# A change to a kernel

A Trainium2 kernel in Tile for eight cores. Each change is traced through the code before it is run; then its result is given, and at the end why.

## The inputs

From the reference program:

~~~python
kernel_name = 'mk_early_fusion_d1_tok_img1024_r4_4831ce'
~~~

The reference program's inputs, by name, type and shape, before any split over the cores:

~~~text
x: bfloat16 [16, 3, 96, 96]
txt: bfloat16 [16, 32, 256]
L0_tok_cls_token: bfloat16 [1, 1, 256]
L0_tok_cls_pos_embedding: bfloat16 [1, 1, 256]
L0_tok_ln1_g: bfloat16 [768]
L0_tok_ln1_b: bfloat16 [768]
L0_tok_W: bfloat16 [768, 256]
L0_tok_bias: bfloat16 [256]
L0_tok_ln2_g: bfloat16 [256]
L0_tok_ln2_b: bfloat16 [256]
L0_attn_wq: bfloat16 [256, 256]
L0_attn_wk: bfloat16 [256, 256]
L0_attn_wv: bfloat16 [256, 256]
L0_ffn_shared_up: bfloat16 [1, 256, 1024]
L0_ffn_shared_down: bfloat16 [1, 1024, 256]
L0_ffn_routed_up: bfloat16 [8, 256, 1024]
L0_ffn_routed_down: bfloat16 [8, 1024, 256]
L0_ffn_router_w: bfloat16 [256, 8]
~~~

## The kernel

This version passes the check below.

~~~python
import numpy as np
import ml_dtypes
from concourse import mybir
from concourse.libnrt import PhysicalAddress
from concourse.replica_groups import get_dma_mask_from_physical, logical_to_physical_core_id
BF = mybir.dt.bfloat16
F32 = mybir.dt.float32
F16 = mybir.dt.float16
ALU = mybir.AluOpType
ACT = mybir.ActivationFunctionType
AX = mybir.AxisListType
EPS = 1e-5
NP_, NT = 72, 66
NTOK = NP_ + NT
def input_shard_spec():
    s = ("core_a", "core_b", "hbm")
    return {"x": (s, None, None, None), "txt": (s, None, None)}
def _consts():
    bf = ml_dtypes.bfloat16
    ppos = np.tile(np.arange(1, 37), 2)
    tpos = np.concatenate([np.tile(np.arange(37, 69), 2), [0, 0]])
    pos = np.concatenate([ppos, tpos]).astype(np.float32)
    i = np.arange(128, dtype=np.float32)
    theta = np.power(np.float32(10000.0), -2.0 * (i - 1.0) / 256).astype(np.float32)
    ang = (pos[:, None] * theta[None, :]).astype(np.float32)
    cos, sin = np.cos(ang).T, np.sin(ang).T
    rope = (np.stack([cos, sin, -sin], 1) / 4.0).reshape(128, 414)
    yy, xx = np.meshgrid(np.arange(6), np.arange(6), indexing="ij")
    omega = np.arange(64, dtype=np.float32) / np.float32(63)
    omega = (1.0 / np.power(np.float32(10000.0), omega)).astype(np.float32)
    y = yy.reshape(-1)[:, None].astype(np.float32) * omega[None]
    x = xx.reshape(-1)[:, None].astype(np.float32) * omega[None]
    pe = np.concatenate([np.sin(x), np.cos(x), np.sin(y), np.cos(y)], 1).astype(np.float32)
    pe2 = np.concatenate([pe, pe], 0)
    pb = np.repeat([0, 1], 36)
    tb = np.concatenate([np.repeat([0, 1], 32), [0, 1]])
    bat = np.concatenate([pb, tb])
    cbb = np.zeros((72, 276), np.float32)
    for r in range(72):
        cbb[r, pb[r] * 69 + ppos[r]] = 1
    for r in range(66):
        cbb[r, 138 + tb[r] * 69 + tpos[r]] = 1
    return rope.astype(np.float16), pe2, cbb.astype(bf)
def kernel(tc, ins, outs):
    nc = tc.nc
    out = outs[0]
    rope_c, pe_c, cbb_c = _consts()
    rope_d = nc.inline_tensor(rope_c, name="ropec")
    pe_d = nc.inline_tensor(pe_c, name="pec")
    cbb_d = nc.inline_tensor(cbb_c, name="cbbc")
    V, S, G, T = nc.vector, nc.scalar, nc.gpsimd, nc.tensor
    with tc.sbuf_pool(name="sb", bufs=1) as sb, tc.sbuf_pool(name="hid", bufs=5) as hp, \
            tc.psum_pool(name="ps", bufs=5) as ps, tc.psum_pool(name="pacc", bufs=1) as pacc:
        def bank(name, dt=F32):
            return ps.tile([128, 512 if dt == F32 else 1024], dt, name=name, tag="bank")
        with tc.manual_schedule():
            S.preload_act_table_set("abs_reciprocal_sqrt_and_small")
            xs = sb.tile([48, 2, 6, 96], BF, name="xs")
            wsb = sb.tile([48, 16, 256], BF, name="wsb")
            idb = sb.tile([128, 128], BF, name="idb")
            sel = sb.tile([16, 80], BF, name="sel")
            cbb = sb.tile([72, 276], BF, name="cbb")
            cf = sb.tile([128, 414], F16, name="cf")
            pe = sb.tile([NP_, 256], F32, name="pe")
            g16 = sb.tile([16, 48], BF, name="g16")
            b16 = sb.tile([16, 48], BF, name="b16")
            tin = sb.tile([NT, 256], BF, name="tin")
            tps = sb.tile([NT, 256], BF, name="tps")
            brow = sb.tile([98, 256], BF, name="brow")
            V.memset(brow[96:98], 0.0)
            wq = sb.tile([128, 2, 256], BF, name="wq")
            wk = sb.tile([128, 2, 256], BF, name="wk")
            wv = sb.tile([128, 2, 256], BF, name="wv")
            g2 = sb.tile([NP_, 256], BF, name="g2")
            b2 = sb.tile([NP_, 256], BF, name="b2")
            rwb = sb.tile([128, 2, 8], BF, name="rwb")
            lrow = sb.tile([98, 72], F16, name="lrow")
            x = ins["x"]
            wview = ins["L0_tok_W"].rearrange("(ph pw c) d -> c ph pw d", ph=16, pw=16, c=3)
            def ldx(e, b, c):
                e.dma_start(out=xs[c * 16:c * 16 + 16, b], in_=x[b, c].rearrange("(hp ph) w -> ph hp w", ph=16))
            def ldw(e, c):
                e.dma_start(out=wsb[c * 16:c * 16 + 16], in_=wview[c])
            SP = nc.sync
            def row1(ap):
                return ap.rearrange("(a d) -> a d", a=1)
            dum = sb.tile([128, 512], BF, name="dum")
            V.memset(dum[:], 0.0)
            SP.dma_start(out=g16[:], in_=ins["L0_tok_ln1_g"].rearrange("(p f) -> p f", p=16))
            V.memset(sel[:], 0.0)
            G.affine_select(out=sel[:], in_=sel[:], compare_op=ALU.not_equal, fill=1.0, base=32, pattern=[[-1, 80]], channel_multiplier=1)
            ldx(G, 1, 2)
            G.dma_start(out=b16[:], in_=ins["L0_tok_ln1_b"].rearrange("(p f) -> p f", p=16))
            ldw(G, 2)
            for b, c in ((0, 0), (0, 1), (0, 2), (1, 0), (1, 1)):
                ldx(SP, b, c)
            ldw(SP, 0)
            ldw(SP, 1)
            SP.dma_start(out=tin[0:64], in_=ins["txt"].rearrange("b t d -> (b t) d"))
            G.dma_start(out=tin[64:66], in_=ins["L0_tok_cls_token"].rearrange("a b d -> (a b) d").to_broadcast([2, 256]))
            G.dma_start(out=tps[64:66], in_=ins["L0_tok_cls_pos_embedding"].rearrange("a b d -> (a b) d").to_broadcast([2, 256]))
            G.memset(idb[:], 0.0)
            G.affine_select(out=idb[:], in_=idb[:], compare_op=ALU.not_equal, fill=1.0, base=0, pattern=[[-1, 128]], channel_multiplier=1)
            G.memset(lrow[:], 0.0)
            G.tensor_copy(out=lrow[0:72], in_=idb[0:72, 0:72])
            G.dma_start(out=brow[97:98], in_=row1(ins["L0_tok_bias"]))
            SP.dma_start(out=wq[:], in_=ins["L0_attn_wq"].rearrange("(p r) i -> p r i", r=2))
            SP.dma_start(out=wk[:], in_=ins["L0_attn_wk"].rearrange("(p r) i -> p r i", r=2))
            SP.dma_start(out=wv[:], in_=ins["L0_attn_wv"].rearrange("(r p) i -> p r i", r=2))
            SP.dma_start(out=g2[:], in_=row1(ins["L0_tok_ln2_g"]).to_broadcast([NP_, 256]))
            SP.dma_start(out=pe[:], in_=pe_d[:])
            SP.dma_start(out=b2[:], in_=row1(ins["L0_tok_ln2_b"]).to_broadcast([NP_, 256]))
            SP.dma_start(out=cf[:], in_=rope_d[:])
            SP.dma_start(out=rwb[:], in_=ins["L0_ffn_router_w"].rearrange("(c p) e -> p c e", p=128))
            SP.dma_start(out=cbb[:], in_=cbb_d[:])
            ups, dns = [], []
            srcs = [(ins["L0_ffn_shared_up"], ins["L0_ffn_shared_down"], 0)]
            srcs += [(ins["L0_ffn_routed_up"], ins["L0_ffn_routed_down"], e) for e in range(8)]
            for i, (u, d, e) in enumerate(srcs):
                tu = sb.tile([128, 2, 1024], BF, name=f"u{i}")
                SP.dma_start(out=tu[:], in_=u[e].rearrange("(c p) f -> p c f", p=128))
                td = sb.tile([128, 8, 256], BF, name=f"d{i}")
                SP.dma_start(out=td[:], in_=d[e].rearrange("(p c) d -> p c d", c=8))
                ups.append(tu)
                dns.append(td)
            ones = sb.tile([128, 98], BF, name="ones")
            V.memset(ones[:], 1.0)
            onef = sb.tile([98, 1], F32, name="onef")
            V.memset(onef[:], 1.0)
            eps_t = sb.tile([128, 1], F32, name="eps_t")
            V.memset(eps_t[:], EPS)
            mab = sb.tile([98, 2], F32, name="mab")
            V.memset(mab[96:98, 0:1], 0.0)
            V.memset(mab[96:97, 0:1], -1.0 / 768)
            V.memset(mab[96:98, 1:2], 1.0)
            V.memset(mab[96:97, 1:2], 0.0)
            xg = sb.tile([48, 16, 98], F16, name="xg")
            V.memset(xg[:, :, 72:96], 0.0)
            y = [pacc.tile([128, 512], F32, name=f"y{dc}") for dc in range(2)]
            pfin = pacc.tile([128, 512], F32, name="pfin")
            def warm(k, src=None, n=128):
                a = dum if src is None else src
                for _ in range(k):
                    T.matmul(pfin[:, 0:n], lhsT=a[:, 0:128], rhs=a[:, 0:n], start=True, stop=True)
            warm(5, None, 512)
            pgb = bank("pgb")
            gbs = sb.tile([48, 16], BF, name="gbs")
            xv = xs[:].rearrange("p b h (w q) -> p (b h w) q", q=16)
            xsq = sb.tile([48, 72, 16], BF, name="xsq")
            pst = bank("pst")
            ps2 = bank("ps2")
            R = slice(96, 98)
            h = {}
            h["T"] = sb.tile([NT, 257], F32, name="hT")
            def sel_gb(v, src):
                for c in range(3):
                    T.matmul(pgb[:48, v * 16:v * 16 + 16], lhsT=sel[:, 32 - c * 16:80 - c * 16],
                             rhs=src[:].rearrange("p (w c) -> p w c", c=3)[:, :, c], start=(c == 0), stop=(c == 2))
            row = sb.tile([98, 6, 72], F32, name="row")
            erow = sb.tile([98, 72], F32, name="erow")
            sel_gb(0, g16)
            V.tensor_copy(out=gbs[:], in_=pgb[:48, 0:16])
            V.tensor_copy(out=xg[:, :, 96], in_=gbs[:])
            warm(2, None, 512)
            warm(1, None, 256)
            for b in range(2):
                bs = slice(b * 36, b * 36 + 36)
                V.tensor_tensor(out=xg[:, :, bs].rearrange("p q n -> p n q"), in0=xv[:, bs, :],
                                in1=gbs[:].unsqueeze(1).to_broadcast([48, 36, 16]), op=ALU.mult)
                S.activation(out=xsq[:, bs, :], in_=xv[:, bs, :], func=ACT.Square)
            for q in range(16):
                T.matmul(pst[R, 0:72], lhsT=ones[:48, 0:2], rhs=xv[:, :, q], start=(q == 0), stop=(q == 15))
            sel_gb(1, b16)
            for q in range(16):
                T.matmul(ps2[R, 0:72], lhsT=ones[:48, 0:2], rhs=xsq[:, :, q], start=(q == 0), stop=(q == 15))
            S.activation(out=row[R, 1], in_=pst[R, 0:72], func=ACT.Square, scale=1.0 / 768)
            V.tensor_copy(out=xg[:, :, 97], in_=pgb[:48, 16:32])
            V.scalar_tensor_tensor(out=row[R, 2], in0=ps2[R, 0:72], scalar=1.0 / 768, in1=row[R, 1], op0=ALU.mult, op1=ALU.subtract)
            V.tensor_scalar(out=row[R, 0], in0=pst[R, 0:72], scalar1=mab[R, 0:1], scalar2=None, op0=ALU.mult)
            S.activation(out=row[R, 3], in_=row[R, 2], func=ACT.Abs_reciprocal_sqrt, bias=eps_t[R], scale=1.0)
            S.copy(out=h["T"][0:64, 0:256], in_=tin[0:64])
            badd = sb.tile([NP_, 256], F32, name="badd")
            G.tensor_tensor(out=badd[:], in0=b2[:], in1=pe[:], op=ALU.add)
            idf = sb.tile([128, 128], F32, name="idf")
            G.tensor_copy(out=idf[:], in_=idb[:])
            nidf = sb.tile([72, 72], F32, name="nidf")
            G.tensor_scalar(out=nidf[:], in0=idb[:72, :72], scalar1=-1.0 / 256, scalar2=None, op0=ALU.mult)
            permf = sb.tile([72, 276], F32, name="permf")
            G.tensor_copy(out=permf[:], in_=cbb[:])
            rw = sb.tile([128, 2, 8], F32, name="rw")
            G.tensor_copy(out=rw[:], in_=rwb[:])
            resb = sb.tile([69, 2, 256], F32, name="resb")
            h["P"] = sb.tile([NP_, 257], F32, name="hP")
            G.memset(h["T"][:, 256:257], 1.0)
            rope = cf[:, 0:414].rearrange("p (s n) -> p s n", s=3)
            rqk = sb.tile([128, 4, 2, 69], F16, name="rqk")
            vb_ = sb.tile([69, 2, 257], F16, name="vb_")
            V.memset(vb_[:, :, 256:257], 1.0)
            aTb = sb.tile([128, 2, 2, 69], F16, name="aTb")
            def bn(src, n, name):
                st = sb.tile([128, 6], F32, name="st_" + name)
                V.bn_stats(out=st[:n], in_=src)
                return st
            def ag(st, n, out_):
                V.bn_aggr(out=out_, in_=st[:n])
            def rst(n, name, var, bias=None, scale=1.0):
                r = sb.tile([128, 1], F32, name="rs_" + name)
                S.activation(out=r[:n], in_=var, func=ACT.Abs_reciprocal_sqrt,
                             bias=(eps_t[:n] if bias is None else bias), scale=scale)
                return r
            def var_of(ssq, sm, m2, var):
                V.scalar_tensor_tensor(out=m2, in0=sm, scalar=1.0 / 65536, in1=sm, op0=ALU.mult, op1=ALU.mult)
                V.scalar_tensor_tensor(out=var, in0=ssq, scalar=1.0 / 256, in1=m2, op0=ALU.mult, op1=ALU.subtract)
            def tr_cen(pt, hx, sm, n):
                for ic in range(2):
                    o = pt[:, ic * n:(ic + 1) * n]
                    T.matmul(o, lhsT=hx[:, ic * 128:(ic + 1) * 128], rhs=idf[:n, :n], start=True, stop=False)
                    T.matmul(o, lhsT=sm.to_broadcast([n, 128]), rhs=nidf[:n, :n], start=False, stop=True)
            def mm_qk(nm_, n, cols):
                pq = bank("pq" + nm_)
                for qk, w in ((0, wT["q"]), (1, wT["k"])):
                    for s, r_ in enumerate((0, 1, 0)):
                        o = (qk * 3 + s) * n
                        for ic in range(2):
                            T.matmul(pq[:, o:o + n], lhsT=w[:, ic, r_, :], rhs=cols(ic), start=(ic == 0), stop=(ic == 1))
                return pq
            def rope_mul(pq, n, tab, nm_, step):
                pqv = pq[:, 0:6 * n].rearrange("p (k s m) -> p k s m", k=2, s=3)
                t = sb.tile([128, 2, 2, n], F16, name=f"t{step}{nm_}")
                if step == 0:
                    V.tensor_tensor(out=t[:], in0=pqv[:, :, 0:2], op=ALU.mult,
                                    in1=tab[:, 0, :].unsqueeze(1).unsqueeze(1).to_broadcast([128, 2, 2, n]))
                else:
                    V.tensor_tensor(out=t[:], in0=pqv[:, :, 1:3], op=ALU.mult,
                                    in1=tab[:, 1:3, :].unsqueeze(1).to_broadcast([128, 2, 2, n]))
                return t[:].rearrange("p k s n -> p (k s) n")
            ptw, wT = {}, {}
            def tr_w(nm, w):
                ptw[nm] = bank("pt" + nm, BF)
                for ic in range(2):
                    for r in range(2):
                        T.transpose(ptw[nm][:, (ic * 2 + r) * 128:(ic * 2 + r + 1) * 128], w[:, r, ic * 128:(ic + 1) * 128], idb)
            def cp_w(nm):
                wT[nm] = sb.tile([128, 2, 2, 128], BF, name="wT" + nm)
                S.copy(out=wT[nm][:].rearrange("p a b c -> p (a b c)"), in_=ptw[nm][:, 0:512])
            ecol = sb.tile([72, 1], F32, name="ecol")
            pA = bank("pA")
            for q in range(16):
                T.matmul(pA[:98, 0:256], lhsT=xg[:, q, :], rhs=wsb[:, q, :], start=(q == 0), stop=(q == 15))
            V.tensor_scalar(out=erow[R], in0=row[R, 2], scalar1=EPS, scalar2=EPS, op0=ALU.add, op1=ALU.mult)
            V.tensor_tensor(out=h["T"][64:66, 0:256], in0=tin[64:66], in1=tps[64:66], op=ALU.add)
            V.scalar_tensor_tensor(out=row[R, 4], in0=row[R, 2], scalar=EPS, in1=row[R, 3], op0=ALU.add, op1=ALU.mult)
            V.scalar_tensor_tensor(out=lrow[R], in0=row[R, 4], scalar=mab[R, 1:2], in1=row[R, 0], op0=ALU.mult, op1=ALU.add)
            mvT = sb.tile([NT, 2], F32, name="mvT")
            ag(bn(h["T"][:, 0:256], NT, "aT"), NT, mvT[:])
            cenT = sb.tile([NT, 256], F16, name="cenT")
            V.tensor_scalar(out=cenT[:], in0=h["T"][:, 0:256], scalar1=mvT[:, 0:1], scalar2=None, op0=ALU.subtract)
            uc = sb.tile([98, 256], F16, name="uc")
            S.copy(out=uc[:], in_=pA[:98, 0:256])
            rsT = rst(NT, "aT", mvT[:, 1:2])
            pU = bank("pU")
            warm(1, None, 512)
            warm(1, None, 128)
            tr_w("q", wq)
            T.matmul(pU[:72, 0:256], lhsT=lrow[R], rhs=brow[R], start=True, stop=False)
            T.matmul(pU[:72, 0:256], lhsT=lrow[:], rhs=uc[:], start=False, stop=True)
            T.matmul(pgb[:72, 256:257], lhsT=erow[96:97, :], rhs=onef[96:97, :], start=True, stop=True)
            yy = pU[:72, 0:256]
            dgT = sb.tile([NT, NT], F16, name="dgT")
            V.tensor_scalar(out=dgT[:], in0=idb[:NT, :NT], scalar1=rsT[:NT], scalar2=None, op0=ALU.mult)
            st2 = bn(yy, 72, "p2")
            V.tensor_copy(out=ecol[:], in_=pgb[:72, 256:257])
            cp_w("q")
            patT = bank("patT")
            for ic in range(2):
                T.matmul(patT[:, ic * NT:(ic + 1) * NT], lhsT=cenT[:, ic * 128:(ic + 1) * 128], rhs=dgT[:], start=True, stop=True)
            tr_w("k", wk)
            pTv = patT[:, 0:2 * NT].rearrange("p (c n) -> p c n", c=2)
            mv2 = sb.tile([72, 2], F32, name="mv2")
            ag(st2, 72, mv2[:])
            cp_w("k")
            rs2 = rst(72, "p2", mv2[:, 1:2], ecol[:])
            zz = sb.tile([NP_, 256], F32, name="zz")
            V.scalar_tensor_tensor(out=zz[:], in0=yy, scalar=mv2[:, 0:1], in1=g2[:], op0=ALU.subtract, op1=ALU.mult)
            for ic in range(2):
                S.copy(out=aTb[:, ic, :, 37:69], in_=pTv[:, ic, 0:64].rearrange("p (b t) -> p b t", b=2))
            S.copy(out=aTb[:, :, :, 0], in_=pTv[:, :, 64:66])
            tr_w("v", wv)
            smP = sb.tile([72, 4], F32, name="smP")
            V.scalar_tensor_tensor(out=h["P"][:, 0:256], in0=zz[:], scalar=rs2[:NP_], in1=badd[:], op0=ALU.mult, op1=ALU.add,
                                   accum_out=smP[:, 0:1])
            warm(2, None, 512)
            aTt = sb.tile([128, 2, NT], F16, name="aTt")
            G.tensor_copy(out=aTt[:, :, 0:64].rearrange("p c (b t) -> p c b t", b=2), in_=aTb[:, :, :, 37:69])
            G.tensor_copy(out=aTt[:, :, 64:66], in_=aTb[:, :, :, 0])
            pqT = mm_qk("T", NT, lambda ic: aTt[:, ic, :])
            sqs = sb.tile([72, 256], BF, name="sqs")
            S.activation(out=sqs[:], in_=h["P"][:, 0:256], func=ACT.Square, accum_out=smP[:, 1:2])
            patP = bank("patP")
            tr_cen(patP, h["P"], smP[:, 0:1], 72)
            t0 = rope_mul(pqT, NT, rope[:, :, 72:138], "T", 0)
            for ic in range(2):
                S.copy(out=aTb[:, ic, :, 1:37], in_=patP[:, ic * 72:(ic + 1) * 72].rearrange("p (b t) -> p b t", b=2))
            var_of(smP[:, 1:2], smP[:, 0:1], smP[:, 2:3], smP[:, 3:4])
            rsP = rst(72, "aP", smP[:, 3:4])
            S.preload_act_table_set("exp_and_others")
            pqP = mm_qk("P", 72, lambda ic: aTb[:, ic, :, 1:37])
            prs = bank("prs")
            T.matmul(prs[:, 0:72], lhsT=rsP[:72].to_broadcast([72, 128]), rhs=idf[:72, :72], start=True, stop=True)
            V.tensor_copy(out=h["P"][:, 256:257], in_=rsP[:72])
            tab = sb.tile([128, 3, 72], F16, name="tab")
            V.tensor_tensor(out=tab[:], in0=rope[:, :, 0:72], in1=prs[:, 0:72].unsqueeze(1).to_broadcast([128, 3, 72]), op=ALU.mult)
            t1 = rope_mul(pqT, NT, rope[:, :, 72:138], "T", 1)
            G.tensor_tensor(out=rqk[:, :, :, 37:69], in0=t0[:, :, 0:64].rearrange("p k (b t) -> p k b t", b=2),
                            in1=t1[:, :, 0:64].rearrange("p k (b t) -> p k b t", b=2), op=ALU.add)
            G.tensor_tensor(out=rqk[:, :, :, 0], in0=t0[:, :, 64:66], in1=t1[:, :, 64:66], op=ALU.add)
            u0 = rope_mul(pqP, 72, tab, "P", 0)
            u1 = rope_mul(pqP, 72, tab, "P", 1)
            V.tensor_tensor(out=rqk[:, :, :, 1:37], in0=u0.rearrange("p k (b t) -> p k b t", b=2),
                            in1=u1.rearrange("p k (b t) -> p k b t", b=2), op=ALU.add)
            hb = sb.tile([69, 2, 257], F32, name="hb")
            for b in range(2):
                o = y[b][:69, 0:257]
                T.matmul(o, lhsT=permf[:72, b * 69:b * 69 + 69], rhs=h["P"][:], start=True, stop=False)
                T.matmul(o, lhsT=permf[:66, 138 + b * 69:207 + b * 69], rhs=h["T"][:], start=False, stop=True)
            cp_w("v")
            pv = bank("pv")
            for b in range(2):
                for ic in range(2):
                    T.matmul(pv[:69, b * 256:(b + 1) * 256], lhsT=aTb[:, ic, b, :], rhs=wT["v"][:, ic].rearrange("p r c -> p (r c)"),
                             start=(ic == 0), stop=(ic == 1))
            for b in range(2):
                S.copy(out=hb[:, b], in_=y[b][:69, 0:257])
            for b in range(2):
                S.activation(out=vb_[:, b, 0:256], in_=pv[:69, b * 256:(b + 1) * 256], func=ACT.Copy, scale=hb[:, b, 256:257])
            pSm = bank("pSm")
            pSt = bank("pSt")
            nm = sb.tile([69, 2], BF, name="nm")
            for b in range(2):
                for s in range(2):
                    T.matmul(pSm[:69, b * 69:b * 69 + 69], lhsT=rqk[:, s, b, :], rhs=rqk[:, 2 + s, b, :], start=(s == 0), stop=(s == 1))
            for b in range(2):
                for s in range(2):
                    T.matmul(pSt[:69, b * 69:b * 69 + 69], lhsT=rqk[:, 2 + s, b, :], rhs=rqk[:, s, b, :],
                             start=(b == 0 and s == 0), stop=False)
            V.tensor_reduce(out=nm[:], in_=pSm[:69, 0:138].rearrange("p (b k) -> p b k", b=2), axis=AX.X, op=ALU.max, negate=True)
            warm(1, None, 512)
            for b in range(2):
                T.matmul(pSt[:69, b * 69:b * 69 + 69], lhsT=nm[:, b:b + 1].to_broadcast([69, 69]), rhs=idb[:69, :69],
                         start=False, stop=(b == 1))
            prT = sb.tile([69, 2, 69], F16, name="prT")
            S.activation(out=prT[:].rearrange("p b q -> p (b q)"), in_=pSt[:69, 0:138], func=ACT.Exp)
            warm(1, None, 512)
            junk = sb.tile([128, 1], F32, name="junk")
            S.preload_act_table_set("abs_reciprocal_sqrt_and_small")
            pR = bank("pR")
            for b in range(2):
                T.matmul(pR[:69, b:b + 1], lhsT=prT[:, b, :], rhs=vb_[:, b, 256:257], start=True, stop=True)
            ri = sb.tile([69, 2], F32, name="ri")
            V.reciprocal(out=ri[:], in_=pR[:69, 0:2])
            pO = [bank("pO0"), bank("pO1")]
            for b in range(2):
                T.matmul(pO[b][:69, 0:256], lhsT=prT[:, b, :], rhs=vb_[:, b, 0:256], start=True, stop=True)
            warm(4, None, 512)
            h1 = sb.tile([69, 2, 256], F32, name="h1")
            sm = sb.tile([69, 6], F32, name="sm")
            vr = sb.tile([69, 2, 2], F32, name="vr")
            sq0 = sb.tile([69, 256], BF, name="sq0")
            ph = [bank("ph0"), bank("ph1")]
            h1t = sb.tile([128, 2, NTOK], F32, name="h1t")
            a2b = sb.tile([128, 2, NTOK], F16, name="a2b")
            for b in range(2):
                V.scalar_tensor_tensor(out=h1[:, b], in0=pO[b][:69, 0:256], scalar=ri[:, b:b + 1], in1=hb[:, b, 0:256],
                                       op0=ALU.mult, op1=ALU.add, accum_out=sm[:, b:b + 1])
            S.activation(out=sq0[:], in_=h1[:, 0], func=ACT.Square, accum_out=sm[:, 2:3])
            for b in range(2):
                tr_cen(ph[b], h1[:, b], sm[:, b:b + 1], 69)
                S.copy(out=h1t[:, :, b * 69:b * 69 + 69], in_=ph[b][:, 0:138].rearrange("p (c t) -> p c t", c=2))
            ag(bn(h1[:, 1], 69, "b1"), 69, vr[:, 1, :])
            var_of(sm[:, 2:3], sm[:, 0:1], sm[:, 3:4], vr[:, 0, 1:2])
            rsb = sb.tile([69, 2], F32, name="rsb")
            S.activation(out=rsb[:], in_=vr[:, :, 1], func=ACT.Abs_reciprocal_sqrt, bias=eps_t[:69], scale=1.0)
            S.activation(out=junk[:69], in_=rsb[:, 0:1], func=ACT.Gelu)
            warm(1, None, 512)
            pl = bank("pl")
            for b in range(2):
                for ic in range(2):
                    T.matmul(pl[:69, b * 8:b * 8 + 8], lhsT=h1t[:, ic, b * 69:b * 69 + 69], rhs=rw[:, ic, :], start=(ic == 0), stop=(ic == 1))
            prb = bank("prb")
            for b in range(2):
                T.matmul(prb[:, b * 69:b * 69 + 69], lhsT=rsb[:, b:b + 1].to_broadcast([69, 128]), rhs=idf[:69, :69], start=True, stop=True)
            V.tensor_tensor(out=a2b[:], in0=h1t[:], in1=prb[:, 0:NTOK].unsqueeze(1).to_broadcast([128, 2, NTOK]), op=ALU.mult)
            mean = sb.tile([69, 2], F32, name="mean")
            G.tensor_scalar(out=mean[:], in0=sm[:, 0:2], scalar1=1.0 / 256, scalar2=None, op0=ALU.mult)
            for b in range(2):
                G.tensor_scalar(out=resb[:, b], in0=h1[:, b], scalar1=mean[:, b:b + 1], scalar2=rsb[:, b:b + 1], op0=ALU.subtract, op1=ALU.mult)
                G.tensor_tensor(out=resb[:, b], in0=resb[:, b], in1=h1[:, b], op=ALU.add)
            gat = sb.tile([69, 2, 8], F16, name="gat")
            def router():
                lg = pl[:69, 0:16].rearrange("p (g e) -> p g e", g=2)
                rhalf = sb.tile([69, 2], F32, name="rhalf")
                V.tensor_scalar(out=rhalf[:], in0=rsb[:], scalar1=0.5, scalar2=None, op0=ALU.mult)
                m8 = sb.tile([69, 2, 8], F32, name="m8")
                for gi in range(2):
                    V.max(out=m8[:, gi, :], in_=lg[:, gi, :])
                wk_ = sb.tile([69, 6, 2, 8], F32, name="wk_")
                dl, th, mg, ex, rc = (wk_[:, i] for i in range(5))
                V.tensor_tensor(out=dl, in0=lg, in1=m8[:, :, 0:1].to_broadcast([69, 2, 8]), op=ALU.subtract)
                for gi in range(2):
                    S.activation(out=th[:, gi, :], in_=dl[:, gi, :], func=ACT.Tanh, scale=rhalf[:, gi:gi + 1])
                V.tensor_tensor(out=mg, in0=lg, in1=m8[:, :, 1:2].to_broadcast([69, 2, 8]), op=ALU.is_ge)
                V.tensor_scalar(out=rc, in0=th, scalar1=-1.0, scalar2=1.0, op0=ALU.mult, op1=ALU.add)
                V.reciprocal(out=rc, in_=rc)
                V.scalar_tensor_tensor(out=ex, in0=th, scalar=1.0, in1=rc, op0=ALU.add, op1=ALU.mult)
                es = sb.tile([69, 2], F32, name="es")
                V.tensor_reduce(out=es[:], in_=ex, axis=AX.X, op=ALU.add)
                V.tensor_tensor(out=ex, in0=ex, in1=mg, op=ALU.mult)
                V.reciprocal(out=es[:], in_=es[:])
                V.tensor_tensor(out=gat[:], in0=ex, in1=es[:].unsqueeze(2).to_broadcast([69, 2, 8]), op=ALU.mult)
            gb = sb.tile([128, 8, NTOK], F16, name="gb")
            def gate_bcast():
                pgt = bank("pgt")
                for b in range(2):
                    T.matmul(pgt[:8, b * 69:b * 69 + 69], lhsT=gat[:, b, :], rhs=idb[:69, :69], start=True, stop=True)
                gT = sb.tile([8, NTOK], F16, name="gT")
                V.tensor_copy(out=gT[:], in_=pgt[:8, 0:NTOK])
                return gT
            def gate_bcast2(gT):
                for e0 in (0, 3, 6):
                    ne = min(3, 8 - e0)
                    pg = bank("pg")
                    for e in range(ne):
                        T.matmul(pg[:, e * NTOK:(e + 1) * NTOK], lhsT=idb[0:8, e0 + e:e0 + e + 1].to_broadcast([8, 128]), rhs=gT[:],
                                 start=True, stop=True)
                    (S.copy if e0 == 3 else V.tensor_copy)(out=gb[:, e0:e0 + ne].rearrange("p a b -> p (a b)"), in_=pg[:, 0:ne * NTOK])
            hids = {}
            def up_chunk(i, f0):
                if f0 == 0:
                    hids[i] = hp.tile([128, 8, NTOK], F16, name="hid")
                nf = min(3, 8 - f0)
                pb = bank("pb")
                for f in range(nf):
                    for ic in range(2):
                        T.matmul(pb[:, f * NTOK:(f + 1) * NTOK], lhsT=ups[i][:, ic, f0 + f:1024:8], rhs=a2b[:, ic, :],
                                 start=(ic == 0), stop=(ic == 1))
                hv = hids[i][:, f0:f0 + nf, :]
                S.activation(out=hv.rearrange("p a b -> p (a b)"), in_=pb[:, 0:nf * NTOK], func=ACT.Gelu)
            def up(i):
                for f0 in (0, 3, 6):
                    up_chunk(i, f0)
            def gate_mul(i):
                for f0 in (0, 3, 6):
                    nf = min(3, 8 - f0)
                    hv = hids[i][:, f0:f0 + nf, :]
                    V.tensor_tensor(out=hv, in0=hv, in1=gb[:, i - 1, :].unsqueeze(1).to_broadcast([128, nf, NTOK]), op=ALU.mult)
            def down(i):
                for dc in range(2):
                    for f in range(8):
                        T.matmul(y[dc][:, 0:NTOK], lhsT=dns[i][:, f, dc * 128:(dc + 1) * 128], rhs=hids[i][:, f, :],
                                 start=(i == 0 and f == 0), stop=False)
            LAST = (6, 7, 8)
            yl = {}
            def down_last(b, dc, i):
                dst = y[dc][:, 0:69] if b == 0 else yl[dc][:, 0:69]
                for f in range(8):
                    T.matmul(dst, lhsT=dns[i][:, f, dc * 128:(dc + 1) * 128], rhs=hids[i][:, f, b * 69:b * 69 + 69],
                             start=(b == 1 and i == LAST[0] and f == 0), stop=(i == LAST[-1] and f == 7))
            up_chunk(0, 0)
            router()
            up_chunk(0, 3)
            up_chunk(0, 6)
            up(1)
            up(2)
            gT = gate_bcast()
            down(0)
            gate_bcast2(gT)
            up(3)
            for i in range(1, 6):
                gate_mul(i)
                down(i)
                if i + 3 <= 7:
                    up(i + 3)
                if i == 4:
                    up(8)
            for i in LAST:
                gate_mul(i)
            ysb = sb.tile([128, 2, NTOK], F16, name="ysb")
            ylb = sb.tile([128, 2, 69], F16, name="ylb")
            fin = [sb.tile([69, 256], BF, name=f"fin{b}") for b in range(2)]
            every = [sb.tile([69, 8, 256], BF, name=f"every{b}") for b in range(2)]
            pf = {}
            for b in range(2):
                G.memset(every[b][:], 0.0)
            def tr_out(b, dc, src, first, last):
                T.matmul(pf[b][:69, dc * 128:dc * 128 + 128], lhsT=src, rhs=idb[:], start=first, stop=last)
            def add_out(b, dc):
                cs = slice(dc * 128, dc * 128 + 128)
                V.tensor_tensor(out=fin[b][:, cs], in0=pf[b][:69, cs], in1=resb[:, b, cs], op=ALU.add)
            for dc in range(2):
                for i in LAST:
                    down_last(0, dc, i)
                (V.tensor_copy if dc else S.copy)(out=ysb[:, dc, :], in_=y[dc][:, 0:NTOK])
            yl[0] = pfin
            yl[1] = bank("yl1")
            pf[0] = bank("pf0")
            pf[1] = bank("pf1")
            down_last(1, 0, 6)
            tr_out(0, 0, ysb[:, 0, 0:69], True, True)
            down_last(1, 0, 7)
            tr_out(0, 1, ysb[:, 1, 0:69], True, True)
            down_last(1, 0, 8)
            add_out(0, 0)
            add_out(0, 1)
            S.copy(out=ylb[:, 0, :], in_=yl[0][:, 0:69])
            down_last(1, 1, 6)
            tr_out(1, 0, ysb[:, 0, 69:138], True, False)
            down_last(1, 1, 7)
            tr_out(1, 0, ylb[:, 0, :], False, True)
            down_last(1, 1, 8)
            tr_out(1, 1, ysb[:, 1, 69:138], True, False)
            add_out(1, 0)
            V.tensor_copy(out=ylb[:, 1, :], in_=yl[1][:, 0:69])
            tr_out(1, 1, ylb[:, 1, :], False, True)
            add_out(1, 1)
        cuts = [(0, 0, 69), (1, 0, 36), (1, 36, 69)]
        with tc.collective(replica_groups=[list(range(8))], shared_outs=[every[0][:], every[1][:]], sems=3) as cc:
            for arm in tc.SwitchCoreId([mybir.EngineType.Pool], n=256):
                me = arm.logical % 8
                src = logical_to_physical_core_id(arm.logical, arm.node_id_4, trn_type="TRN2")
                dst = logical_to_physical_core_id(arm.logical - me, arm.node_id_4, trn_type="TRN2")
                pa = PhysicalAddress.from_phys(dst, node_id=arm.node_id_4)
                mask = get_dma_mask_from_physical(src, dst)
                if me:
                    for k, (b, p0, p1) in enumerate(cuts):
                        cc.remote_dma(every[b][p0:p1, me], fin[b][p0:p1], remote_sem=cc.sems[k], pid=pa.pnc, routing_id=pa.rid,
                                      dma_engine_mask=mask)
                else:
                    cc.wait_entry_barrier(synchronizes=[every[0][:], every[1][:]])
                    n_in = 0
                    for r in range(1, 8):
                        p = logical_to_physical_core_id(arm.logical + r, arm.node_id_4, trn_type="TRN2")
                        n_in += bin(get_dma_mask_from_physical(p, dst)).count("1")
                    for k, (b, p0, p1) in enumerate(cuts):
                        cc.wait_inc(cc.sems[k], n_in, acquire=[every[b][p0:p1]])
        ov = out.rearrange("(r b) t d -> b t r d", b=2)
        for b in range(2):
            S.dma_start(out=ov[b, :, 0], in_=fin[b][:])
        for b, p0, p1 in cuts:
            SP.dma_start(out=ov[b, p0:p1, 1:8], in_=every[b][p0:p1, 1:8])
~~~

## The check

Each version is built for the chip and then run in the instruction-level simulator with its race detector on. The run must end, and the outputs must be finite and agree with the reference within bounds. A version can fail by a data race, a semaphore race, a deadlock, NaN or inf, wrong values, a read of memory that it has not written, or a refusal by the build. The simulator fills memory that was never written with NaN and refuses most reads of bytes that still belong to an earlier tile. Tile gives a tile its slot at its first write; tiles of one tag take their slots in the order in which the code first writes them, while other ready work may be reordered; a deadlock over slots is found when the kernel is built.

## Change 1, to the kernel above

~~~diff
--- before.py
+++ after.py
@@ -151,7 +151,7 @@
             ps2 = bank("ps2")
             R = slice(96, 98)
             h = {}
-            h["T"] = sb.tile([NT, 257], F32, name="hT")
+            h["T"] = sb.tile([NT, 258], F16, name="hT")
             def sel_gb(v, src):
                 for c in range(3):
                     T.matmul(pgb[:48, v * 16:v * 16 + 16], lhsT=sel[:, 32 - c * 16:80 - c * 16],
@@ -183,19 +183,19 @@
             G.tensor_tensor(out=badd[:], in0=b2[:], in1=pe[:], op=ALU.add)
             idf = sb.tile([128, 128], F32, name="idf")
             G.tensor_copy(out=idf[:], in_=idb[:])
-            nidf = sb.tile([72, 72], F32, name="nidf")
-            G.tensor_scalar(out=nidf[:], in0=idb[:72, :72], scalar1=-1.0 / 256, scalar2=None, op0=ALU.mult)
-            permf = sb.tile([72, 276], F32, name="permf")
-            G.tensor_copy(out=permf[:], in_=cbb[:])
+            cv = sb.tile([128, 385], BF, name="cv")
+            G.memset(cv[:, 0:384], -1.0 / 256)
+            G.memset(cv[:, 384:385], 1.0 / 256)
+            G.tensor_scalar(out=cv[:, 128:256], in0=idb[:], scalar1=-1.0 / 256, scalar2=None, op0=ALU.add)
             rw = sb.tile([128, 2, 8], F32, name="rw")
             G.tensor_copy(out=rw[:], in_=rwb[:])
             resb = sb.tile([69, 2, 256], F32, name="resb")
-            h["P"] = sb.tile([NP_, 257], F32, name="hP")
-            G.memset(h["T"][:, 256:257], 1.0)
+            h["P"] = sb.tile([NP_, 258], F16, name="hP")
+            V.memset(h["T"][:, 256:257], 1.0)
             rope = cf[:, 0:414].rearrange("p (s n) -> p s n", s=3)
             rqk = sb.tile([128, 4, 2, 69], F16, name="rqk")
-            vb_ = sb.tile([69, 2, 257], F16, name="vb_")
-            V.memset(vb_[:, :, 256:257], 1.0)
+            vb_ = sb.tile([69, 2, 258], F16, name="vb_")
+            V.memset(vb_[:, :, 257:258], 1.0)
             aTb = sb.tile([128, 2, 2, 69], F16, name="aTb")
             def bn(src, n, name):
                 st = sb.tile([128, 6], F32, name="st_" + name)
@@ -211,11 +211,11 @@
             def var_of(ssq, sm, m2, var):
                 V.scalar_tensor_tensor(out=m2, in0=sm, scalar=1.0 / 65536, in1=sm, op0=ALU.mult, op1=ALU.mult)
                 V.scalar_tensor_tensor(out=var, in0=ssq, scalar=1.0 / 256, in1=m2, op0=ALU.mult, op1=ALU.subtract)
-            def tr_cen(pt, hx, sm, n):
+            def tr_cen(pt, hx, n, rhs):
                 for ic in range(2):
                     o = pt[:, ic * n:(ic + 1) * n]
-                    T.matmul(o, lhsT=hx[:, ic * 128:(ic + 1) * 128], rhs=idf[:n, :n], start=True, stop=False)
-                    T.matmul(o, lhsT=sm.to_broadcast([n, 128]), rhs=nidf[:n, :n], start=False, stop=True)
+                    T.matmul(o, lhsT=hx[:, ic * 128:(ic + 1) * 128], rhs=rhs, start=True, stop=False)
+                    T.matmul(o, lhsT=hx[:, 257:258].to_broadcast([n, 128]), rhs=rhs, start=False, stop=True)
             def mm_qk(nm_, n, cols):
                 pq = bank("pq" + nm_)
                 for qk, w in ((0, wT["q"]), (1, wT["k"])):
@@ -253,8 +253,7 @@
             V.scalar_tensor_tensor(out=lrow[R], in0=row[R, 4], scalar=mab[R, 1:2], in1=row[R, 0], op0=ALU.mult, op1=ALU.add)
             mvT = sb.tile([NT, 2], F32, name="mvT")
             ag(bn(h["T"][:, 0:256], NT, "aT"), NT, mvT[:])
-            cenT = sb.tile([NT, 256], F16, name="cenT")
-            V.tensor_scalar(out=cenT[:], in0=h["T"][:, 0:256], scalar1=mvT[:, 0:1], scalar2=None, op0=ALU.subtract)
+            V.tensor_scalar(out=h["T"][:, 257:258], in0=mvT[:, 0:1], scalar1=-1.0, scalar2=None, op0=ALU.mult)
             uc = sb.tile([98, 256], F16, name="uc")
             S.copy(out=uc[:], in_=pA[:98, 0:256])
             rsT = rst(NT, "aT", mvT[:, 1:2])
@@ -272,36 +271,45 @@
             V.tensor_copy(out=ecol[:], in_=pgb[:72, 256:257])
             cp_w("q")
             patT = bank("patT")
-            for ic in range(2):
-                T.matmul(patT[:, ic * NT:(ic + 1) * NT], lhsT=cenT[:, ic * 128:(ic + 1) * 128], rhs=dgT[:], start=True, stop=True)
+            tr_cen(patT, h["T"], NT, dgT[:])
             tr_w("k", wk)
-            pTv = patT[:, 0:2 * NT].rearrange("p (c n) -> p c n", c=2)
             mv2 = sb.tile([72, 2], F32, name="mv2")
             ag(st2, 72, mv2[:])
             cp_w("k")
             rs2 = rst(72, "p2", mv2[:, 1:2], ecol[:])
             zz = sb.tile([NP_, 256], F32, name="zz")
             V.scalar_tensor_tensor(out=zz[:], in0=yy, scalar=mv2[:, 0:1], in1=g2[:], op0=ALU.subtract, op1=ALU.mult)
+            aTt = sb.tile([128, 2, NT], F16, name="aTt")
+            S.copy(out=aTt[:].rearrange("p c n -> p (c n)"), in_=patT[:, 0:2 * NT])
+            pwv = bank("pwv")
             for ic in range(2):
-                S.copy(out=aTb[:, ic, :, 37:69], in_=pTv[:, ic, 0:64].rearrange("p (b t) -> p b t", b=2))
-            S.copy(out=aTb[:, :, :, 0], in_=pTv[:, :, 64:66])
-            tr_w("v", wv)
+                for r in range(2):
+                    T.matmul(pwv[:, ic * 256:(ic + 1) * 256], lhsT=wv[:, r, ic * 128:(ic + 1) * 128],
+                             rhs=cv[:, 128 - r * 128:384 - r * 128], start=(r == 0), stop=(r == 1))
+            for ic in range(2):
+                for r in range(2):
+                    T.matmul(pgb[:, 300 + ic:301 + ic], lhsT=wv[:, r, ic * 128:(ic + 1) * 128], rhs=cv[:, 384:385],
+                             start=(r == 0), stop=(r == 1))
+            wvT = sb.tile([128, 2, 257], F16, name="wvT")
+            G.tensor_copy(out=wvT[:, :, 0:256], in_=pwv[:, 0:512].rearrange("p (c n) -> p c n", c=2))
+            G.tensor_copy(out=wvT[:, :, 256], in_=pgb[:, 300:302])
             smP = sb.tile([72, 4], F32, name="smP")
             V.scalar_tensor_tensor(out=h["P"][:, 0:256], in0=zz[:], scalar=rs2[:NP_], in1=badd[:], op0=ALU.mult, op1=ALU.add,
                                    accum_out=smP[:, 0:1])
             warm(2, None, 512)
-            aTt = sb.tile([128, 2, NT], F16, name="aTt")
-            G.tensor_copy(out=aTt[:, :, 0:64].rearrange("p c (b t) -> p c b t", b=2), in_=aTb[:, :, :, 37:69])
-            G.tensor_copy(out=aTt[:, :, 64:66], in_=aTb[:, :, :, 0])
             pqT = mm_qk("T", NT, lambda ic: aTt[:, ic, :])
+            G.tensor_copy(out=aTb[:, :, :, 37:69], in_=aTt[:, :, 0:64].rearrange("p c (b t) -> p c b t", b=2))
+            G.tensor_copy(out=aTb[:, :, :, 0], in_=aTt[:, :, 64:66])
+            V.tensor_scalar(out=h["P"][:, 257:258], in0=smP[:, 0:1], scalar1=-1.0 / 256, scalar2=None, op0=ALU.mult)
             sqs = sb.tile([72, 256], BF, name="sqs")
             S.activation(out=sqs[:], in_=h["P"][:, 0:256], func=ACT.Square, accum_out=smP[:, 1:2])
             patP = bank("patP")
-            tr_cen(patP, h["P"], smP[:, 0:1], 72)
+            tr_cen(patP, h["P"], 72, idb[:72, :72])
             t0 = rope_mul(pqT, NT, rope[:, :, 72:138], "T", 0)
             for ic in range(2):
                 S.copy(out=aTb[:, ic, :, 1:37], in_=patP[:, ic * 72:(ic + 1) * 72].rearrange("p (b t) -> p b t", b=2))
             var_of(smP[:, 1:2], smP[:, 0:1], smP[:, 2:3], smP[:, 3:4])
+            t1 = rope_mul(pqT, NT, rope[:, :, 72:138], "T", 1)
             rsP = rst(72, "aP", smP[:, 3:4])
             S.preload_act_table_set("exp_and_others")
             pqP = mm_qk("P", 72, lambda ic: aTb[:, ic, :, 1:37])
@@ -310,7 +318,6 @@
             V.tensor_copy(out=h["P"][:, 256:257], in_=rsP[:72])
             tab = sb.tile([128, 3, 72], F16, name="tab")
             V.tensor_tensor(out=tab[:], in0=rope[:, :, 0:72], in1=prs[:, 0:72].unsqueeze(1).to_broadcast([128, 3, 72]), op=ALU.mult)
-            t1 = rope_mul(pqT, NT, rope[:, :, 72:138], "T", 1)
             G.tensor_tensor(out=rqk[:, :, :, 37:69], in0=t0[:, :, 0:64].rearrange("p k (b t) -> p k b t", b=2),
                             in1=t1[:, :, 0:64].rearrange("p k (b t) -> p k b t", b=2), op=ALU.add)
             G.tensor_tensor(out=rqk[:, :, :, 0], in0=t0[:, :, 64:66], in1=t1[:, :, 64:66], op=ALU.add)
@@ -318,21 +325,22 @@
             u1 = rope_mul(pqP, 72, tab, "P", 1)
             V.tensor_tensor(out=rqk[:, :, :, 1:37], in0=u0.rearrange("p k (b t) -> p k b t", b=2),
                             in1=u1.rearrange("p k (b t) -> p k b t", b=2), op=ALU.add)
-            hb = sb.tile([69, 2, 257], F32, name="hb")
-            for b in range(2):
-                o = y[b][:69, 0:257]
-                T.matmul(o, lhsT=permf[:72, b * 69:b * 69 + 69], rhs=h["P"][:], start=True, stop=False)
-                T.matmul(o, lhsT=permf[:66, 138 + b * 69:207 + b * 69], rhs=h["T"][:], start=False, stop=True)
-            cp_w("v")
-            pv = bank("pv")
+            hb = sb.tile([69, 2, 256], F32, name="hb")
+            hm = sb.tile([69, 2, 2], F32, name="hm")
+            for b in range(2):
+                o = y[b][:69, 0:258]
+                T.matmul(o, lhsT=cbb[:72, b * 69:b * 69 + 69], rhs=h["P"][:], start=True, stop=False)
+                T.matmul(o, lhsT=cbb[:66, 138 + b * 69:207 + b * 69], rhs=h["T"][:], start=False, stop=True)
+            pv = [bank("pv0"), bank("pv1")]
             for b in range(2):
                 for ic in range(2):
-                    T.matmul(pv[:69, b * 256:(b + 1) * 256], lhsT=aTb[:, ic, b, :], rhs=wT["v"][:, ic].rearrange("p r c -> p (r c)"),
-                             start=(ic == 0), stop=(ic == 1))
-            for b in range(2):
-                S.copy(out=hb[:, b], in_=y[b][:69, 0:257])
-            for b in range(2):
-                S.activation(out=vb_[:, b, 0:256], in_=pv[:69, b * 256:(b + 1) * 256], func=ACT.Copy, scale=hb[:, b, 256:257])
+                    T.matmul(pv[b][:69, 0:257], lhsT=aTb[:, ic, b, :], rhs=wvT[:, ic], start=(ic == 0), stop=(ic == 1))
+            for b in range(2):
+                S.copy(out=hm[:, b], in_=y[b][:69, 256:258])
+            for b in range(2):
+                S.activation(out=vb_[:, b, 0:257], in_=pv[b][:69, 0:257], func=ACT.Copy, scale=hm[:, b, 0:1])
+            for b in range(2):
+                S.activation(out=hb[:, b], in_=y[b][:69, 0:256], func=ACT.Identity, bias=hm[:, b, 1:2], scale=1.0)
             pSm = bank("pSm")
             pSt = bank("pSt")
             nm = sb.tile([69, 2], BF, name="nm")
@@ -355,12 +363,12 @@
             S.preload_act_table_set("abs_reciprocal_sqrt_and_small")
             pR = bank("pR")
             for b in range(2):
-                T.matmul(pR[:69, b:b + 1], lhsT=prT[:, b, :], rhs=vb_[:, b, 256:257], start=True, stop=True)
+                T.matmul(pR[:69, b:b + 1], lhsT=prT[:, b, :], rhs=vb_[:, b, 257:258], start=True, stop=True)
             ri = sb.tile([69, 2], F32, name="ri")
             V.reciprocal(out=ri[:], in_=pR[:69, 0:2])
             pO = [bank("pO0"), bank("pO1")]
             for b in range(2):
-                T.matmul(pO[b][:69, 0:256], lhsT=prT[:, b, :], rhs=vb_[:, b, 0:256], start=True, stop=True)
+                T.matmul(pO[b][:69, 0:257], lhsT=prT[:, b, :], rhs=vb_[:, b, 0:257], start=True, stop=True)
             warm(4, None, 512)
             h1 = sb.tile([69, 2, 256], F32, name="h1")
             sm = sb.tile([69, 6], F32, name="sm")
@@ -370,31 +378,35 @@
             h1t = sb.tile([128, 2, NTOK], F32, name="h1t")
             a2b = sb.tile([128, 2, NTOK], F16, name="a2b")
             for b in range(2):
-                V.scalar_tensor_tensor(out=h1[:, b], in0=pO[b][:69, 0:256], scalar=ri[:, b:b + 1], in1=hb[:, b, 0:256],
-                                       op0=ALU.mult, op1=ALU.add, accum_out=sm[:, b:b + 1])
+                V.scalar_tensor_tensor(out=h1[:, b], in0=pO[b][:69, 0:256], scalar=ri[:, b:b + 1], in1=hb[:, b],
+                                       op0=ALU.mult, op1=ALU.add)
+            rsb = sb.tile([69, 2], F32, name="rsb")
             S.activation(out=sq0[:], in_=h1[:, 0], func=ACT.Square, accum_out=sm[:, 2:3])
             for b in range(2):
-                tr_cen(ph[b], h1[:, b], sm[:, b:b + 1], 69)
-                S.copy(out=h1t[:, :, b * 69:b * 69 + 69], in_=ph[b][:, 0:138].rearrange("p (c t) -> p c t", c=2))
+                for ic in range(2):
+                    T.transpose(ph[b][:, ic * 69:(ic + 1) * 69], h1[:, b, ic * 128:(ic + 1) * 128], idf[:69, :69])
+            S.activation(out=rsb[:, 0:1], in_=sm[:, 2:3], func=ACT.Abs_reciprocal_sqrt, bias=eps_t[:69], scale=1.0 / 256)
+            S.copy(out=h1t[:, :, 0:69], in_=ph[0][:, 0:138].rearrange("p (c t) -> p c t", c=2))
             ag(bn(h1[:, 1], 69, "b1"), 69, vr[:, 1, :])
-            var_of(sm[:, 2:3], sm[:, 0:1], sm[:, 3:4], vr[:, 0, 1:2])
-            rsb = sb.tile([69, 2], F32, name="rsb")
-            S.activation(out=rsb[:], in_=vr[:, :, 1], func=ACT.Abs_reciprocal_sqrt, bias=eps_t[:69], scale=1.0)
+            S.activation(out=rsb[:, 1:2], in_=vr[:, 1, 1:2], func=ACT.Abs_reciprocal_sqrt, bias=eps_t[:69], scale=1.0)
+            V.tensor_copy(out=h1t[:, :, 69:138], in_=ph[1][:, 0:138].rearrange("p (c t) -> p c t", c=2))
             S.activation(out=junk[:69], in_=rsb[:, 0:1], func=ACT.Gelu)
             warm(1, None, 512)
             pl = bank("pl")
+            prb = bank("prb")
+            for b in range(2):
+                T.matmul(prb[:, b * 69:b * 69 + 69], lhsT=rsb[:, b:b + 1].to_broadcast([69, 128]), rhs=idf[:69, :69], start=True, stop=True)
+            V.tensor_tensor(out=a2b[:], in0=h1t[:], in1=prb[:, 0:NTOK].unsqueeze(1).to_broadcast([128, 2, NTOK]), op=ALU.mult)
             for b in range(2):
                 for ic in range(2):
                     T.matmul(pl[:69, b * 8:b * 8 + 8], lhsT=h1t[:, ic, b * 69:b * 69 + 69], rhs=rw[:, ic, :], start=(ic == 0), stop=(ic == 1))
-            prb = bank("prb")
-            for b in range(2):
-                T.matmul(prb[:, b * 69:b * 69 + 69], lhsT=rsb[:, b:b + 1].to_broadcast([69, 128]), rhs=idf[:69, :69], start=True, stop=True)
-            V.tensor_tensor(out=a2b[:], in0=h1t[:], in1=prb[:, 0:NTOK].unsqueeze(1).to_broadcast([128, 2, NTOK]), op=ALU.mult)
-            mean = sb.tile([69, 2], F32, name="mean")
-            G.tensor_scalar(out=mean[:], in0=sm[:, 0:2], scalar1=1.0 / 256, scalar2=None, op0=ALU.mult)
-            for b in range(2):
-                G.tensor_scalar(out=resb[:, b], in0=h1[:, b], scalar1=mean[:, b:b + 1], scalar2=rsb[:, b:b + 1], op0=ALU.subtract, op1=ALU.mult)
-                G.tensor_tensor(out=resb[:, b], in0=resb[:, b], in1=h1[:, b], op=ALU.add)
+            mean = sb.tile([69, 4], F32, name="mean")
+            for b in range(2):
+                V.tensor_tensor(out=mean[:, b:b + 1], in0=pO[b][:69, 256:257], in1=ri[:, b:b + 1], op=ALU.mult)
+            G.tensor_tensor(out=mean[:, 0:2], in0=mean[:, 0:2], in1=hm[:, :, 1], op=ALU.subtract)
+            G.tensor_scalar(out=mean[:, 2:4], in0=rsb[:], scalar1=1.0, scalar2=None, op0=ALU.add)
+            for b in range(2):
+                G.tensor_scalar(out=resb[:, b], in0=h1[:, b], scalar1=mean[:, 2 + b:3 + b], scalar2=mean[:, b:b + 1], op0=ALU.mult, op1=ALU.add)
             gat = sb.tile([69, 2, 8], F16, name="gat")
             def router():
                 lg = pl[:69, 0:16].rearrange("p (g e) -> p g e", g=2)
~~~

### Trace

1. The diff, hunk by hunk.
 - `h["T"]` becomes `[66, 258]` F16.
 - `nidf` and `permf` go. `cv` `[128, 385]` BF arrives, built by two `G.memset` and a `G.tensor_scalar`. `h["P"]` becomes `[72, 258]` F16, and the memset of `h["T"]` column 256 moves to V. `vb_` becomes 258 wide, with its ones in column 257.
 - `tr_cen` takes `rhs` and reads `hx[:, 257:258]`.
 - `cenT` goes; V writes `h["T"][:, 257:258]`.
 - `patT` is filled through `tr_cen`; S copies it to `aTt`. `tr_w("v", wv)` is replaced by matmuls into the new bank `pwv` and into `pgb[:, 300:302]`. Two `G.tensor_copy` fill `wvT` `[128, 2, 257]`. G then copies `aTt` to `aTb`, and V writes `h["P"][:, 257:258]`.
 - `t1` moves earlier.
 - `hb` loses a column, `hm` `[69, 2, 2]` is new, `pv` becomes two banks, and `cbb` serves as lhsT.
 - `pR` uses column 257; `pO` is 257 wide.
 - h1 is transposed by `T.transpose`, `rsb` is written in two columns, and `mean` and `resb` are rebuilt.

2. `cv`. `G.memset(cv[:, 0:384], -1.0 / 256)` covers columns 0..383 and the second memset covers 384, so all 385 are written. `cv[:, 128:256]` is then `idb` minus 1/256, and `idb` is filled earlier on G. For r=0 the slice is 128:384, with the identity on outputs 0..127; for r=1 it is 0:256, with the identity on outputs 128..255. That matches `"(r p) i -> p r i"`, where row r*128+p is output d. `pwv` therefore holds the transposed wv with its mean over d subtracted. The values are right.

3. The `pwv` writes. For each ic two matmuls accumulate into 256 F32 columns; ic=0 ends before ic=1 starts, and 2 × 256 × 4 = 2048 bytes is one bank. The `start` of ic=1 clears bits over the bank but leaves the finished data. The same holds for `pgb[:, 300 + ic:301 + ic]`. The `ecol` value in `pgb` column 256 is data that a later clear does not erase, and it is copied earlier by `V.tensor_copy(out=ecol[:], ...)`.

4. The evacuation: `G.tensor_copy(out=wvT[:, :, 0:256], in_=pwv[:, 0:512].rearrange("p (c n) -> p c n", c=2))`. Which engine and which memory are these? `V, S, G, T = nc.vector, nc.scalar, nc.gpsimd, nc.tensor` makes G the GpSimd engine. `pwv = bank("pwv")` returns `ps.tile(...)`, and `ps` is `tc.psum_pool(name="ps", bufs=5)`. So a GpSimd instruction has a PSUM input. The Trainium skill's PSUM page says that GpSimd has no read or write port to PSUM, and that such an operation fails the back end's verifier with "GPSIMD Instructions cannot access PSUM". Could Tile reroute it? The engine is named explicitly rather than through `nc.any`, so the choice is not left to the scheduler.

5. The next line, `G.tensor_copy(out=wvT[:, :, 256], in_=pgb[:, 300:302])`, has the same fault: `pgb = bank("pgb")` is also PSUM. Do the kernel's other G reads touch PSUM? `badd`, `idf`, `rw`, `lrow`, the `rqk` adds and the new `aTb` copies read only `sb` tiles. The two `wvT` copies stand alone, and both lie on the unconditional path.

6. Could a slot deadlock in tag "bank" be met earlier? First writes run pgb, pst, ps2, pA, ptq, pU, patT, ptk, pwv, pqT, patP, pqP, prs, pv0, pv1. At `pwv` the live tiles are at most pgb, pU, patT, ptk and pwv, five in five slots; pst, ps2, pA and ptq have had all their reads emitted. `pqT` follows the last reads of pU (`zz`), patT (`aTt`) and ptk (`cp_w("k")`). `t1` now precedes `pqP`, so pqT is freed sooner. At `pv` the live tiles are pv0 and pv1, with prs and pqP already read. No cycle appears.

7. `h` in F16. Column 256 of `h["T"]` is set by V, column 257 by V from `mvT`; columns 0..255 come from S and V as before. `h["P"]` column 257 comes from `smP[:, 0:1]` and column 256 from `rsP`, both before the `y[b]` matmul that reads all 258 columns. `tr_cen` reads column 257 after its write in each case. Nothing unwritten is read here.

8. `hm` and the centring. `hm[:, b, 0]` is the permuted scale and `hm[:, b, 1]` the permuted negative mean; `ACT.Identity` with that bias makes `hb` centred. V's columns are centred, and column 256 of `wvT` carries the mean of v. Hence h1 has mean near zero, and `rsb[:, 0:1]` from the sum of squares over 256 plus eps is the right rstd. `resb` is h1 × (1 + rsb) + mean, where mean is the attention mean minus `hm[:, :, 1]`; this equals the earlier expression. `vb_` columns 0..256 are written by S and column 257 by the memset, and `pR` reads 257. These close.

9. The rest. `T.transpose` of F32 h1 into an F32 bank has matching dtypes. `hb` is read whole by `in1=hb[:, b]` at width 256. `h1t` halves are written by S and V before `a2b` and `pl`. The removed names `nidf`, `permf`, `cenT` and `pTv` have no remaining reader. The `accum_out=sm[:, b:b + 1]` columns removed are read nowhere now.

10. Weighing. The arithmetic, coverage and slots hold. The two GpSimd reads of PSUM in steps 4 and 5 are certain on every schedule and arise when the kernel is built, before any data moves. The forecast is a refusal by the build on the operand rule.

Verdict before the run: the build refuses it (chance of passing: 3 in 100).

### Result

The version was refused by the build.

~~~text
ValueError: I-379 (InstTensorCopy): ins[0], tensor 'pwv_369', is in PSUM, which the Pool engine (nc.gpsimd) cannot read or write, and the compiler refuses it. Issue this instruction on nc.vector or nc.scalar, or give it a tensor in SBUF
~~~

## Trying a fix

Step 4 found this fault, and step 5 its twin. The message's `pwv_369` is the bank `pwv`, and `ins[0]` of the `InstTensorCopy` is its read by `G.tensor_copy` into `wvT`. The copy of `pgb[:, 300:302]` would meet the same rule next. Both need an engine that reads PSUM; `nc.scalar` took the replaced `cp_w("v")`.

~~~diff
--- before.py
+++ after.py
@@ -292,6 +292,6 @@
                              start=(r == 0), stop=(r == 1))
             wvT = sb.tile([128, 2, 257], F16, name="wvT")
-            G.tensor_copy(out=wvT[:, :, 0:256], in_=pwv[:, 0:512].rearrange("p (c n) -> p c n", c=2))
-            G.tensor_copy(out=wvT[:, :, 256], in_=pgb[:, 300:302])
+            S.copy(out=wvT[:, :, 0:256], in_=pwv[:, 0:512].rearrange("p (c n) -> p c n", c=2))
+            S.copy(out=wvT[:, :, 256], in_=pgb[:, 300:302])
             smP = sb.tile([72, 4], F32, name="smP")
             V.scalar_tensor_tensor(out=h["P"][:, 0:256], in0=zz[:], scalar=rs2[:NP_], in1=badd[:], op0=ALU.mult, op1=ALU.add,
~~~

Both reads of PSUM now stand on the Scalar engine, and no other GpSimd operand is in PSUM. The copies precede the first write of `pqT`, so `pwv` and `pgb` are released without a cycle among the five slots. Later, `pO` stays live until `mean`, but `ph` is read before `prb`, so four banks suffice. The remaining risk is a second refusal or the F16 rounding of `h`, and it looks small. Chance of passing: 86 in 100.

The patched version passed the check.

The run confirms that both evacuations build on `S.copy` and that the rest of the change agrees with the reference within bounds; the patched version was not run on a chip. The patch cures the fault for the check and gives up only the placing of these two copies on GpSimd. `V.tensor_copy` could serve as well, since VectorE reads PSUM. That was not run, and neither line was tested alone.

## Why change 1 failed

The deciding rule is that GpSimd can neither read nor write PSUM, as the Trainium skill's PSUM page states. Before the change, the transposed `wv` left PSUM through `cp_w("v")`, whose `S.copy` runs on ScalarE, an engine that may read PSUM. The build stops before any instruction runs, so no order of events or data value matters.

On a chip. The build refuses this version, so no program exists and nothing reaches a chip.

The trace in hindsight. The forecast was right. Step 4 decided it, by tracing `G` to `nc.gpsimd` and `pwv` to the PSUM pool. Step 5 found the second copy, from `pgb`; the message does not name it, but the repair moves it too. The patched version keeps everything else. Its pass shows, for the build and the simulator, that no slot deadlock arises, as step 6 held, that nothing unwritten is read, as step 7 held, and that the centring of steps 2 and 8 gives outputs within bounds.

To carry over. When a change adds or moves a PSUM evacuation, trace the engine alias and the pool of each operand. No instruction issued on `nc.gpsimd`, a copy or any other, may have a PSUM tile as an input or an output.
